# A change to a kernel

A Trainium2 kernel in raw Bass. Each change is traced through the code before it is run; then its result is given, and at the end why.

## The inputs

From the reference program:

~~~python
kernel_name = 'mk_flamingo_gated_d4_seqx_r8_5a6b1c'
~~~

The reference program's inputs, by name, type and shape:

~~~text
x: float32 [8, 56, 256]
ctx_2048: float32 [8, 1500, 256]
mask_BxS2_ik0: int32 [8, 1500]
mask_BxS2_bf1: bool [8, 1500]
g_xattn: float32 [4]
g_ffn: float32 [4]
L0_xattn_Wq: float32 [256, 256]
L0_xattn_bq: float32 [256]
L0_xattn_Wk: float32 [256, 256]
L0_xattn_bk: float32 [256]
L0_xattn_Wv: float32 [256, 256]
L0_xattn_bv: float32 [256]
L0_xattn_Wo: float32 [256, 256]
L0_xattn_bo: float32 [256]
L0_xattn_ln_gamma: float32 [256]
L0_xattn_ln_beta: float32 [256]
L0_xattn_residual_scale: float32 []
L0_ffn_w_gate_router: float32 [8, 256]
L0_ffn_w_gate_proj: float32 [8, 96, 256]
L0_ffn_w_up_proj: float32 [8, 96, 256]
L0_ffn_w_down_proj: float32 [8, 256, 96]
L1_xattn_Wq: float32 [256, 256]
L1_xattn_Wk: float32 [256, 64]
L1_xattn_Wv: float32 [256, 64]
L1_xattn_Wo: float32 [256, 256]
L1_ffn_gate_w: float32 [32, 256]
L1_ffn_Wg: float32 [32, 96, 256]
L1_ffn_Wu: float32 [32, 96, 256]
L1_ffn_Wd: float32 [32, 256, 96]
L2_xattn_Wq: float32 [256, 256]
L2_xattn_Wg: float32 [256, 256]
L2_xattn_bg: float32 [256]
L2_xattn_Wkv: float32 [512, 256]
L2_xattn_Wo: float32 [256, 256]
L2_ffn_W_router: float32 [256, 8]
L2_ffn_We_gate: float32 [8, 256, 176]
L2_ffn_We_up: float32 [8, 256, 176]
L2_ffn_We_down: float32 [8, 176, 256]
L2_ffn_Ws_gate: float32 [256, 352]
L2_ffn_Ws_up: float32 [256, 352]
L2_ffn_Ws_down: float32 [352, 256]
L3_xattn_Wq: float32 [256, 256]
L3_xattn_bq: float32 [256]
L3_xattn_Wkv: float32 [256, 512]
L3_xattn_bkv: float32 [512]
L3_xattn_Wp: float32 [256, 256]
L3_xattn_bp: float32 [256]
L3_ffn_wa: float32 [256, 16]
L3_ffn_rg: float32 [16, 256, 128]
L3_ffn_rgb: float32 [16, 128]
L3_ffn_rw1: float32 [16, 256, 128]
L3_ffn_rb1: float32 [16, 128]
L3_ffn_rw2: float32 [16, 128, 256]
L3_ffn_rb2: float32 [16, 256]
L3_ffn_sg: float32 [2, 256, 128]
L3_ffn_sgb: float32 [2, 128]
L3_ffn_sw1: float32 [2, 256, 128]
L3_ffn_sb1: float32 [2, 128]
L3_ffn_sw2: float32 [2, 128, 256]
L3_ffn_sb2: float32 [2, 256]
~~~

## The kernel

This version passes the check below. Parts that the changes do not touch are left out, as marked.

~~~python
import math
import numpy as np
import concourse.bass as bass
from concourse import mybir
from contextlib import ExitStack
FP32 = mybir.dt.float32
BF16 = mybir.dt.bfloat16
U32 = mybir.dt.uint32
I32 = mybir.dt.int32
U8 = mybir.dt.uint8
ALU = mybir.AluOpType
ACT = mybir.ActivationFunctionType
X_AXIS = mybir.AxisListType.X
XY_AXES = mybir.AxisListType.XY
B, S, D = 8, 56, 256
N_TOK = B * S
TT, NT = 112, 4
T = 1500
# ... lines 19 to 26 left out
class Stage:
# ... lines 28 to 33 left out
    def sem(self, name):
        self.semaphores.append(self.stack.enter_context(self.nc.semaphore(f"{self.name}_{name}")))
        return self.semaphores[-1]
    def sems(self, name, n):
        return [self.sem(f"{name}{k}") for k in range(n)]
# ... lines 39 to 59 left out
def in_order(engine, sem, start=0):
    count = [start]
    def link(instruction):
        count[0] += 1
        instruction.then_inc(sem, 1)
        engine.wait_ge(sem, count[0])
        return count[0]
    return link
# ... lines 68 to 92 left out
def norm_stage(P, k):
    nc = P.nc
    with Stage(nc, f"norm{k}") as st:
# ... lines 96 to 102 left out
        xn_ready, turned_done = st.sem("xn_ready"), st.sems("turned_done", KT)
        block = st.block()
        @block.vector
        def _(dve):
            link = in_order(dve, dve_step)
# ... lines 108 to 132 left out
def ffn_stage(P, k, E, n, F, routing, weight_e, biased=False):
    nc, dram = P.nc, P.dram
    with Stage(nc, f"ffn{k}") as st:
# ... lines 136 to 163 left out
        w_loaded, act_ready, gate_done = st.sems("w_loaded", 2), st.sems("act_ready", 2), st.sems("gate_done", 2)
        up_done, h_ready = st.sems("up_done", 2), st.sems("h_ready", 2)
        down_done, acc_done = st.sems("down_done", 2), st.sems("acc_done", 2)
# ... lines 167 to 221 left out
        def _(act):
# ... lines 223 to 225 left out
            elif routing == "sigmoid":
# ... lines 227 to 240 left out
        def _(dve):
            link = in_order(dve, dve_step)
# ... lines 243 to 253 left out
            else:
# ... lines 255 to 270 left out
                elif routing == "sigmoid":
# ... lines 272 to 330 left out
def xattn0_stage(P):
    nc, dram = P.nc, P.dram
    HH = 8
    with Stage(nc, "xa0") as st:
# ... lines 335 to 337 left out
        mask_i = st.sb("mask_i", [KP, B * KN], I32)
        keep = st.sb("keep", [KP, B * KN])
# ... lines 340 to 343 left out
        ctxT = [st.sb(f"ctxT{s}", [128, KT, T]) for s in range(2)]
        kT = [st.sb(f"kT{s}", [128, 2, T]) for s in range(2)]
# ... lines 346 to 351 left out
        num, den, rden, unit = (st.sb(n, [128, S]) for n in ("num", "den", "rden", "unit"))
# ... lines 353 to 359 left out
        loaded, ctx_loaded = st.sem("loaded"), st.sems("ctx_loaded", 2)
        q_done, q_ready = st.sem("q_done"), st.sem("q_ready")
        proj_done, proj_free = st.sems("proj_done", 2), st.sems("proj_free", 2)
        qblk_ready, att_done = st.sems("qblk_ready", 2), st.sems("att_done", 2)
        score_done, clip_done = st.sems("score_done", 3), st.sems("clip_done", 3)
        exp_done, pv_done, acc_done = st.sems("exp_done", 3), st.sems("pv_done", 3), st.sems("acc_done", 3)
        den_done, taken = st.sem("den_done"), st.sems("taken", 2)
        dve_step, scale_ready = st.sem("dve_step"), st.sems("scale_ready", 2)
# ... lines 368 to 376 left out
        def _(sp):
# ... lines 378 to 382 left out
            with sp.Fori(0, B // 2) as i:
# ... lines 384 to 388 left out
        def _(pe):
# ... lines 390 to 396 left out
            with pe.Fori(0, B // 2) as i:
                for s in range(2):
# ... lines 399 to 414 left out
                    def weigh(m):
# ... lines 416 to 431 left out
                    for m in range(M):
# ... lines 433 to 437 left out
                        if m >= 2:
                            weigh(m - 2)
                        if m == KN + 4:
                            total(0)
                    weigh(M - 2)
                    weigh(M - 1)
                    total(1)
            pe.wait_ge(taken[1], B + 1)
# ... lines 446 to 451 left out
        def _(pool):
            nc.gpsimd.memset(zeros[:], 0.0).then_inc(zeros_ready, 1)
            pool.wait_ge(zeros_ready, 1)
            with pool.Fori(0, B // 2) as i:
# ... lines 456 to 478 left out
        def _(act):
# ... lines 480 to 483 left out
            with act.Fori(0, B // 2) as i:
# ... lines 485 to 504 left out
        def _(dve):
            link = in_order(dve, dve_step)
# ... lines 507 to 509 left out
            with dve.Fori(0, B // 2) as i:
                for s in range(2):
# ... lines 512 to 520 left out
                    def take(h):
# ... lines 522 to 534 left out
                        done(nc.vector.tensor_reduce(den[:], den_m[:].rearrange("p a q -> p q a"), X_AXIS, ALU.add))
                        done(nc.vector.tensor_reduce(num[:], num_m[:].rearrange("p a q -> p q a"), X_AXIS, ALU.add))
                        done(nc.vector.reciprocal(rden[:], den[:]))
                        done(nc.vector.tensor_tensor(unit[:], den[:], rden[:], ALU.mult))
# ... lines 539 to 550 left out
            link = in_order(dve, dve_step, 2 + 9 * 2 * B)
# ... lines 552 to 568 left out
def xattn1_stage(P):
    nc, dram = P.nc, P.dram
    G, HG, GD = 4, 4, 64
    R, NR = 128, 7
    KA = GD + 3
    with Stage(nc, "xa1") as st:
# ... lines 575 to 579 left out
        ctxT = [st.sb(f"ctxT{s}", [128, KT, T]) for s in range(2)]
        kA = [st.sb(f"kA{s}", [KA, T]) for s in range(2)]
        v = [st.sb(f"v{s}", [KP, KN, GD]) for s in range(2)]
        qA = [st.sb(f"qA{s}", [KA, G, HG, S]) for s in range(2)]
        keep = [st.sb(f"keep{s}", [GD + 1, T], U8) for s in range(2)]
        probs = [st.sb(f"probs{r}", [R, T]) for r in range(2)]
        probsT = [st.sb(f"probsT{r}", [KP, KN, R]) for r in range(2)]
        negmax, den, rden = st.sb("negmax", [R, NR]), st.sb("den", [R, NR]), st.sb("rden", [R, NR])
        num_m = st.sb("num_m", [GD, G, HG, S])
        score_ps = st.ps("score", [128, 3, 512])
        turn_ps = [st.ps(f"turn{r}", [128, 512]) for r in range(2)]
        pv_ps = st.ps("pv", [GD, 1024])
        proj_ps = st.ps("proj", [128, 512])
        loaded, ctx_loaded, keep_loaded = st.sem("loaded"), st.sems("ctx_loaded", 2), st.sems("keep_loaded", 2)
        q_done, q_ready = st.sem("q_done"), st.sem("q_ready")
        proj_done, proj_free = st.sem("proj_done"), st.sem("proj_free")
        qA_ready, mask_ready, pv_done = st.sems("qA_ready", 2), st.sems("mask_ready", 2), st.sems("pv_done", 2)
        score_done, max_done, exp_done, norm_done = (st.sem("score_done"), st.sem("max_done"), st.sem("exp_done"),
                                                     st.sem("norm_done"))
        turn_done, turn_free = st.sems("turn_done", 2), st.sems("turn_free", 2)
# ... lines 600 to 607 left out
        def _(sp):
# ... lines 609 to 615 left out
            with sp.Fori(0, B // 2) as i:
# ... lines 617 to 622 left out
        def _(pe):
# ... lines 624 to 632 left out
            with pe.Fori(0, B // 2) as i:
# ... lines 634 to 685 left out
            pe.wait_ge(taken, B + 1)
# ... lines 687 to 692 left out
        def _(pool):
            with pool.Fori(0, B // 2) as i:
# ... lines 695 to 703 left out
        def _(act):
# ... lines 705 to 707 left out
            with act.Fori(0, B // 2) as i:
                for s in range(2):
# ... lines 710 to 723 left out
                    for r in range(NR):
                        act.wait_ge(max_done, NR * b + r + 1)
                        nc.scalar.activation(probs[r % 2][:], score_ps[:, :, 0:KC], ACT.Exp, bias=negmax[:, r:r + 1],
                                             accum_out=den[:, r:r + 1]).then_inc(exp_done, 1)
# ... lines 728 to 731 left out
        def _(dve):
# ... lines 733 to 740 left out
            with dve.Fori(0, B // 2) as i:
                for s in range(2):
# ... lines 743 to 747 left out
                    for r in range(NR):
# ... lines 749 to 755 left out
                        nc.vector.reciprocal(rden[:, r:r + 1], den[:, r:r + 1]).then_inc(dve_step, 1)
# ... lines 757 to 772 left out
def xattn2_stage(P):
    nc, dram = P.nc, P.dram
    with Stage(nc, "xa2") as st:
# ... lines 776 to 781 left out
        ctxT = [st.sb(f"ctxT{s}", [128, KT, T]) for s in range(2)]
# ... lines 783 to 791 left out
        loaded, ctx_loaded = st.sem("loaded"), st.sems("ctx_loaded", 2)
        q_done, q_low, q_exp, gate_done, gate_ready = (st.sem("q_done"), st.sem("q_low"), st.sem("q_exp"),
                                                       st.sem("gate_done"), st.sem("gate_ready"))
        kv_done, low_done, relu_done, exp_done = (st.sems(n, RING) for n in ("kv_done", "low_done", "relu_done", "exp_done"))
        fk_done, used = st.sems("fk_done", RING), st.sems("used", RING)
        v_done = st.sems("v_done", RING)
        sum_done, sum_read, out_done, out_read = st.sems("sum_done", 2), st.sem("sum_read"), st.sem("out_done"), st.sem("out_read")
# ... lines 799 to 804 left out
        def _(sp):
# ... lines 806 to 809 left out
            with sp.Fori(0, B // 2) as i:
# ... lines 811 to 815 left out
        def _(pe):
# ... lines 817 to 825 left out
            with pe.Fori(0, B // 2) as i:
# ... lines 827 to 860 left out
            pe.wait_ge(out_read, B + 1)
# ... lines 862 to 867 left out
        def _(act):
# ... lines 869 to 875 left out
            with act.Fori(0, B // 2) as i:
# ... lines 877 to 886 left out
        def _(dve):
# ... lines 888 to 898 left out
            with dve.Fori(0, B // 2) as i:
# ... lines 900 to 937 left out
def xattn3_stage(P):
    nc = P.nc
    P.kT_dram = nc.dram_tensor("k_parts", (3, D, B, T), BF16).ap()
    P.qT_dram = nc.dram_tensor("q_parts", (3, D, N_TOK), BF16).ap()
    with Stage(nc, "xa3") as keep:
        values = keep.sb("values", [128, B * KN * D])
        P.v32 = values[0:KP].rearrange("p (n d) -> p n d", d=D)
        halves = values[0:KP].bitcast(BF16).rearrange("p (a n) -> p a n", a=4)
        P.v8 = values[0:KP].bitcast(BF16)[:, 0:B * KN * D].rearrange("p (n d) -> p n d", d=D)
# ... lines 947 to 955 left out
def xattn3_keys(P):
    nc, dram = P.nc, P.dram
    KE = KP + 1
    with Stage(nc, "xa3k") as st:
        wkv, bkv = st.sb("wkv", [128, KT, 2 * D]), st.sb("bkv", [128, 2 * D])
        ident16 = st.sb("ident16", [128, 128], BF16)
        ctxT = [st.sb(f"ctxT{s}", [128, KT, T]) for s in range(2)]
# ... lines 963 to 967 left out
        turned = [st.sb(f"turned{h}", [128, T], BF16) for h in range(2)]
# ... lines 969 to 971 left out
        turn_ps = [st.ps(f"turn{h}", [128, 2, 1024], BF16) for h in range(2)]
        loaded, ctx_loaded, ident_ready = st.sem("loaded"), st.sems("ctx_loaded", 2), st.sem("ident_ready")
        kv_done, kv_read = st.sems("kv_done", RING), st.sems("kv_read", RING)
        dve_step, ints_ready, khat_done = st.sem("dve_step"), st.sem("ints_ready"), st.sem("khat_done")
        part_done, rest_done = st.sems("part_done", 3), st.sems("rest_done", 2)
        turn_done, copied, stored = st.sems("turn_done", 2), st.sems("copied", 2), st.sems("stored", 2)
# ... lines 978 to 983 left out
        def steps(engine, batch):
            with engine.Fori(0, B // 2 - 1) as i:
                for s in range(2):
                    batch(2 * i + s, s, 2)
            batch(B - 2, 0, 1)
            batch(B - 1, 1, 0)
        @block.sync
        def _(sp):
# ... lines 992 to 1003 left out
            with sp.Fori(0, B // 2 - 1) as i:
# ... lines 1005 to 1008 left out
            for b in range(B - 2, B):
                store(b)
            for h in range(2):
                sp.wait_ge(stored[h], 16 * 3 * B + 1)
        @block.tensor
        def _(pe):
# ... lines 1015 to 1022 left out
            def turn(b, x):
# ... lines 1024 to 1030 left out
            def batch(b, s, more):
                turns = {5: 0, 9: 1, 11: 2}
                for n in range(KN):
                    if n + RING < KN:
                        if more:
                            project(b + 1, 1 - s, n + RING)
                    elif more == 2:
                        project(b + 2, s, n + RING - KN)
                    if n in turns:
                        turn(b, turns[n])
# ... lines 1041 to 1048 left out
        def _(pool):
# ... lines 1050 to 1052 left out
            def batch(b, s, more):
                pool.wait_ge(part_done[1], b + 1)
                nc.gpsimd.tensor_tensor(kb[s][:], kb[s][:], part[1][:], ALU.subtract).then_inc(rest_done[1], 1)
                if more:
                    khat(b + 1, 1 - s)
            khat(0, 0)
            steps(pool, batch)
        @block.scalar
        def _(act):
            def batch(b, s, more):
                for x, source in enumerate((khat_done, rest_done[0], rest_done[1])):
                    act.wait_ge(source, b + 1)
                    nc.scalar.activation(part[x][:], kb[s][:], ACT.Copy).then_inc(part_done[x], 1)
                    for h in range(2):
                        act.wait_ge(turn_done[h], 3 * b + x + 1)
                        act.wait_ge(stored[h], 16 * (3 * b + x) + 1)
                        nc.scalar.activation(turned[h][:].rearrange("p (a n t) -> p a n t", a=2, n=6),
                                             turn_ps[h][:, :, 0:6 * KE].rearrange("p a (n t) -> p a n t", t=KE)[:, :, :, 0:KP], ACT.Copy)\
                            .then_inc(copied[h], 1)
            steps(act, batch)
        @block.vector
        def _(dve):
            def read(b, s, n):
                dve.wait_ge(kv_done[n % RING], RU * b + n // RING + 1)
                nc.vector.tensor_tensor(kb[s][:, n, :], kv_ps[n % RING][0:KP, 0:D], bkv[0:KP, 0:D], ALU.add)
                nc.vector.tensor_tensor(P.v32[:, bass.ds(b * KN + n, 1), :].rearrange("p o d -> p (o d)"),
                                        kv_ps[n % RING][0:KP, D:2 * D], bkv[0:KP, D:2 * D], ALU.add)\
                    .then_inc(kv_read[n % RING], 1)
            def quantise(b, s, after_another):
                dve.wait_ge(kv_read[RING - 1], RU * b + RU + 1)
                count = [0]
                def done(ins):
                    count[0] += 1
                    ins.then_inc(dve_step, 1)
                    dve.wait_ge(dve_step, 6 * b + count[0] + 1)
                done(nc.vector.tensor_reduce(scale[s][:].rearrange("p n h -> p (n h)"), by_head(kb[s][:]), X_AXIS, ALU.max,
                                             apply_absolute_value=True))
                done(nc.vector.tensor_scalar(scale[s][:], scale[s][:], 1.0 / 127.0, 1e-8, ALU.mult, ALU.max))
                done(nc.vector.reciprocal(inv[s][:], scale[s][:]))
                if after_another:
                    dve.wait_ge(khat_done, b)
                done(nc.vector.tensor_tensor(by_head(ints[:]), by_head(kb[s][:]), wide(inv[s][:]), ALU.mult))
                nc.vector.tensor_scalar(ints[:], ints[:], ROUND, -ROUND, ALU.add, ALU.add).then_inc(ints_ready, 1)
                largest(b, done)
            def largest(b, done):
                done(nc.vector.tensor_reduce(vmax_b[:], P.v32[:, bass.ds(b * KN, KN), :].rearrange("p n d -> p d n"), X_AXIS, ALU.max,
                                             apply_absolute_value=True))
                done(nc.vector.tensor_tensor(P.vmax[:], P.vmax[:], vmax_b[:], ALU.max))
            def batch(b, s, more):
                if more:
                    dve.wait_ge(part_done[2], b + 1)
                for n in range(KN):
                    if more:
                        read(b + 1, 1 - s, n)
                    if n == 7:
                        dve.wait_ge(part_done[0], b + 1)
                        nc.vector.tensor_tensor(kb[s][:], kb[s][:], part[0][:], ALU.subtract).then_inc(rest_done[0], 1)
                if more:
                    quantise(b + 1, 1 - s, True)
            dve.wait_ge(loaded, 32)
            nc.vector.tensor_copy(ident16[:], P.ident[:]).then_inc(ident_ready, 1)
            nc.vector.memset(P.vmax[:], 0.0).then_inc(dve_step, 1)
            for n in range(KN):
                read(0, 0, n)
            quantise(0, 0, False)
            steps(dve, batch)
def xattn3_values_queries(P):
    nc, dram = P.nc, P.dram
    with Stage(nc, "xa3q") as st:
        wq, bq = st.sb("wq", [128, KT, D]), st.sb("bq", [128, D])
        vscaled = [st.sb(f"vscaled{r}", [KP, KN, D]) for r in range(2)]
        vinv, vdiag = st.sb("vinv", [128, 2]), st.sb("vdiag", [128, 2, 128])
        vinv_row = st.sb("vinv_row", [KP, D])
        q, qi, = st.sb("q", [TT, NT, D]), st.sb("qi", [TT, NT, D])
        scale, inv = st.sb("scale", [TT, NT, H]), st.sb("inv", [TT, NT, H])
        part = [st.sb(f"part{x}", [TT, NT, D], BF16) for x in range(3)]
        ident16 = st.sb("ident16", [128, 128], BF16)
        partT = st.sb("partT", [128, 3, 2, N_TOK], BF16)
        q_ps = st.ps("q_ps", [128, NT, D])
        vt_ps, row_ps = st.ps("vt", [128, 512]), st.ps("row", [128, 512])
        turn_ps = [st.ps(f"turn{r}", [128, 1024], BF16) for r in range(2)]
        loaded, q_done, vt_done = st.sem("loaded"), st.sem("q_done"), st.sem("vt_done")
# ... lines 1135 to 1141 stand in the diff
                if b > first:
                    engine.wait_ge(rounded_v[r], b - first)
                engine.tensor_tensor(vscaled[r][:], P.v32[:, b * KN:(b + 1) * KN, :],
                                     vinv_row[:].unsqueeze(1).broadcast_to([KP, KN, D]), ALU.mult).then_inc(scaled_v[r], 1)
                engine.wait_ge(scaled_v[r], b - first + 1)
                if r:
                    engine.wait_ge(scaled_v[0], b // 2 + 1)
                engine.tensor_scalar(P.v8[:, b * KN:(b + 1) * KN, :], vscaled[r][:], ROUND, -ROUND, ALU.add, ALU.add).then_inc(rounded_v[r], 1)
        @block.sync
        def _(sp):
            sp.dma_start(wq[:], dram["x3_wq"].rearrange("(c p) n -> p c n", p=128)).then_inc(loaded, 16)
            sp.dma_start(bq[:], dram["x3_bq"]).then_inc(loaded, 16)
            for x in range(3):
                sp.wait_ge(copied, 2 * x + 2)
                sp.dma_start(P.qT_dram[x].rearrange("(h p) t -> p h t", p=128), partT[:, x]).then_inc(stored, 16)
            sp.wait_ge(stored, 48)
        @block.tensor
        def _(pe):
            load_wait(pe, loaded, 2)
            for j in range(NT):
                for c in range(KT):
                    last = nc.tensor.matmul(q_ps[0:TT, j, :], P.xnT[:, c, j * TT:(j + 1) * TT], wq[:, c, :],
                                            start=(c == 0), stop=(c == KT - 1))
            last.then_inc(q_done, 1)
            pe.wait_ge(parts_done, 1)
            for x in range(3):
                for h in range(2):
                    k = 2 * x + h
                    if k >= 2:
                        pe.wait_ge(copied, k - 1)
                    for j in range(NT):
                        last = nc.tensor.transpose(turn_ps[k % 2][:, j * TT:(j + 1) * TT], part[x][:, j, h * 128:(h + 1) * 128],
                                                   ident16[0:TT, 0:TT])
                    last.then_inc(turn_done, 1)
            for h in range(2):
                last = nc.tensor.transpose(vt_ps[:, h * KP:(h + 1) * KP], P.vmax[:, h * 128:(h + 1) * 128], P.ident[0:KP, 0:KP])
            last.then_inc(vt_done, 1)
            pe.wait_ge(diag_done, 1)
            for h in range(2):
                last = nc.tensor.matmul(row_ps[0:KP, h * 128:(h + 1) * 128], P.ones[:, 0:KP], vdiag[:, h, :], start=True, stop=True)
            last.then_inc(row_done, 1)
        @block.scalar
        def _(act):
            for k in range(6):
                act.wait_ge(turn_done, k + 1)
                nc.scalar.activation(partT[:, k // 2, k % 2, :], turn_ps[k % 2][:, 0:N_TOK], ACT.Copy).then_inc(copied, 1)
        @block.vector
        def _(dve):
            link = in_order(dve, dve_step)
            load_wait(dve, loaded, 2)
            nc.vector.tensor_copy(ident16[:], P.ident[:])
            dve.wait_ge(q_done, 1)
            link(nc.vector.tensor_tensor(q[:], q_ps[0:TT], bq[0:TT, :].unsqueeze(1).broadcast_to([TT, NT, D]), ALU.add))
            link(nc.vector.tensor_scalar(q[:], q[:], 0.25, None, ALU.mult))
            def groups(t):
                return t.rearrange("p j (h e) -> p (j h) e", e=HD)
            def wide(t):
                return t.rearrange("p j h -> p (j h)").unsqueeze(2).broadcast_to([TT, NT * H, HD])
            link(nc.vector.tensor_reduce(scale[:].rearrange("p j h -> p (j h)"), groups(q[:]), X_AXIS, ALU.max, apply_absolute_value=True))
            link(nc.vector.tensor_scalar(scale[:], scale[:], 1.0 / 127.0, 1e-8, ALU.mult, ALU.max))
            link(nc.vector.reciprocal(inv[:], scale[:]))
            link(nc.vector.tensor_tensor(groups(qi[:]), groups(q[:]), wide(inv[:]), ALU.mult))
            link(nc.vector.tensor_scalar(qi[:], qi[:], ROUND, -ROUND, ALU.add, ALU.add))
            link(nc.vector.tensor_tensor(groups(q[:]), groups(qi[:]), wide(scale[:]), ALU.mult))
            for x in range(2):
                link(nc.vector.tensor_copy(part[x][:], q[:]))
                link(nc.vector.tensor_tensor(q[:], q[:], part[x][:], ALU.subtract))
            nc.vector.tensor_copy(part[2][:], q[:]).then_inc(parts_done, 1)
            dve.wait_ge(vt_done, 1)
            link(nc.vector.tensor_reduce(P.v_scale[:], vt_ps[:, 0:2 * KP].rearrange("p (h t) -> p h t", h=2), X_AXIS, ALU.max))
            link(nc.vector.tensor_scalar(P.v_scale[:], P.v_scale[:], 1.0 / 127.0, 1e-8, ALU.mult, ALU.max))
            link(nc.vector.reciprocal(vinv[:], P.v_scale[:]))
            for h in range(2):
                last = nc.vector.tensor_scalar(vdiag[:, h, :], P.ident[:], vinv[:, h:h + 1], None, ALU.mult)
            last.then_inc(diag_done, 1)
            dve.wait_ge(row_done, 1)
            nc.vector.tensor_copy(vinv_row[:], row_ps[0:KP, 0:D]).then_inc(inv_ready, 1)
            dve.wait_ge(inv_ready, 1)
            quantise(nc.vector, 0, 0, VB)
        @block.gpsimd
        def _(pool):
            pool.wait_ge(inv_ready, 1)
            quantise(nc.gpsimd, 1, VB, B)
def attend_order(*streams):
    return [(name, k) for _, name, k in sorted((first + k * step, name, k) for name, count, first, step in streams for k in range(count))]
def xattn3_attend(P):
    nc, dram = P.nc, P.dram
    NK = B * KN
    CHUNK = 2 * KC
    NC = B * T // CHUNK
    NA = NT * NC
    NG = NK // 3
    PER_A, PER_G = NA // 2, NG // 2
    QUARTERS = 4
# ... lines 1236 to 1246 stand in the diff
        qB = [st.sb(f"qB{s}", [128, N_TOK], BF16) for s in range(2)]
        vpad = P.vpad
        zeros, ones16 = st.sb("zeros", [KP, N_TOK], BF16), st.sb("ones16", [KP, HD], BF16)
        ident16 = st.sb("ident16", [128, 128], BF16)
        e = [st.sb(f"e{r}", [KP, 3, N_TOK]) for r in range(2)]
        r8 = [st.sb(f"r8{r}", [KP, 3, N_TOK], BF16) for r in range(2)]
        negmax, esum = ([st.sb(f"{n}{s}", [TT, NT, NC]) for s in range(2)] for n in ("negmax", "esum"))
        diff, corr = st.sb("diff", [TT, NT, NC]), st.sb("corr", [TT, NT, NC])
        negm, m_rest = st.sb("negm", [TT, NT]), st.sb("m_rest", [TT, NT])
        m_parts = st.sb("m_parts", [TT, NT, MROWS], BF16)
        den, rden_h = st.sb("den", [TT, NT]), st.sb("rden_h", [TT, NT])
        ln255 = st.sb("ln255", [128, 1])
        first_ps = [st.ps(f"first{p}", [128, 2, 512]) for p in range(2)]
# ... lines 1260 to 1266 stand in the diff
        keys_scored, keys_exp = st.sem("keys_scored"), st.sem("keys_exp")
        split_done, mT_done, m_ready = st.sem("split_done"), st.sem("mT_done"), st.sem("m_ready")
        diff_done, corr_done = st.sem("diff_done"), st.sem("corr_done")
        round_done, pv_done = st.sems("round_done", 2), st.sems("pv_done", 2)
        dve_step, half_done, half_read = st.sem("dve_step"), st.sem("half_done"), st.sem("half_read")
        pool_step = st.sem("pool_step")
        st.start_at_one(first_summed, keys_exp, round_done, pv_done)
        block = st.block()
        @block.sync
        def _(sp):
            def load_queries(t, loaded, row):
                for g in range(6):
                    sp.dma_start(t[g * HD:(g + 1) * HD, :], P.qT_dram[Q_PART[g], bass.ds(row, HD), :]).then_inc(loaded, 16)
            def load_keys(s, quarter, row):
                b0, nb = quarter * B // QUARTERS, B // QUARTERS
                for g in range(6):
                    sp.dma_start(kS[s][g * HD:(g + 1) * HD, b0 * T:(b0 + nb) * T].rearrange("p (b t) -> p b t", b=nb),
                                 P.kT_dram[K_PART[g], bass.ds(row, HD), b0:b0 + nb, :]).then_inc(k_loaded[s][quarter], 16)
            for s in range(2):
                load_queries(qA[s], qA_loaded[s], s * HD)
                for quarter in range(QUARTERS):
                    load_keys(s, quarter, s * HD)
                load_queries(qB[s], qB_loaded[s], s * HD)
            with sp.Fori(0, H // 2 - 1) as i:
                for s in range(2):
                    h = 2 * i + s
                    sp.wait_ge(first_scored[1], PER_A * h + PER_A)
                    load_queries(qA[s], qA_loaded[s], (h + 2) * HD)
                    for quarter in range(QUARTERS):
                        sp.wait_ge(keys_scored, NG * h + GQ * (quarter + 1))
                        load_keys(s, quarter, (h + 2) * HD)
                    load_queries(qB[s], qB_loaded[s], (h + 2) * HD)
        @block.gpsimd
# ... lines 1300 to 1305 stand in the diff
            for s in range(2):
                nc.gpsimd.tensor_tensor(vpad[s][:, :, s * HD:(s + 1) * HD], P.v8[:, :, s * HD:(s + 1) * HD], ones_wide, ALU.mult)\
                    .then_inc(vpad_ready[s], 1)
            with pool.Fori(0, H // 2 - 1) as i:
                for s in range(2):
                    h = 2 * i + s
                    pool.wait_ge(pv_done[1], PER_G * h + PER_G + 1)
                    nc.gpsimd.tensor_tensor(vpad[s][:, :, bass.ds(i % 4 * (2 * HD) + s * HD, HD)], P.v8[:, :, 0:HD], P.v8[:, :, 0:HD],
                                            ALU.subtract).then_inc(pool_step, 1)
                    pool.wait_ge(pool_step, 3 + h + 1)
                    nc.gpsimd.tensor_tensor(vpad[s][:, :, bass.ds((i + 1) % 4 * (2 * HD) + s * HD, HD)], P.v8[:, :, bass.ds((h + 2) * HD, HD)],
                                            ones_wide, ALU.mult).then_inc(vpad_ready[s], 1)
        @block.tensor
        def _(pe):
            def first(h, s, hs, a):
                p, c, j = a % 2, a // NT, a % NT
                if a == 0:
                    pe.wait_ge(qA_loaded[s], 96 * hs + 96)
                if a % (NA // QUARTERS) == 0:
                    pe.wait_ge(k_loaded[s][a // (NA // QUARTERS)], 96 * hs + 96)
                pe.wait_ge(first_summed[p], PER_A * h + a // 2 + 1)
                for k in range(2):
                    t0 = c * CHUNK + k * KC
                    last = nc.tensor.matmul(first_ps[p][0:TT, k, 0:KC], qA[s][:, j * TT:(j + 1) * TT],
                                            kS[s][:, t0:t0 + KC], start=True, stop=True)
                last.then_inc(first_scored[p], 1)
            def turn(h):
                pe.wait_ge(split_done, h + 1)
                pe.wait_ge(keys_exp, NG * h + 1)
                for j in range(NT):
                    last = nc.tensor.transpose(mT_ps[:, j * TT:(j + 1) * TT], m_parts[:, j, :], ident16[0:TT, 0:TT])
                last.then_inc(mT_done, 1)
            def keys(h, s, hs, g):
                if g == 0:
                    pe.wait_ge(m_ready, h + 1)
                    pe.wait_ge(qB_loaded[s], 96 * hs + 96)
                pe.wait_ge(keys_exp, NG * h + g + 1)
                for k in range(3):
                    t0 = (3 * g + k) * KP
                    last = nc.tensor.matmul(keys_ps[0:KP, k, 0:N_TOK], kS[s][:, t0:t0 + KP], qB[s][:], start=True, stop=True)
                last.then_inc(keys_scored, 1)
            def weigh(h, s, hs, g):
                if g == 0:
                    pe.wait_ge(vpad_ready[s], hs + 1)
                pe.wait_ge(round_done[g % 2], PER_G * h + g // 2 + 2)
                for k in range(3):
                    last = nc.tensor.matmul(out_ps[:, 0:N_TOK], vpad[s][:, 3 * g + k, :], r8[g % 2][:, k, :],
                                            start=False, stop=False, skip_group_check=True)
                last.then_inc(pv_done[g % 2], 1)
            def head(i, s, more=2):
# ... lines 1356 to 1365 stand in the diff
                        keys(h, s, i, k + 2)
                    elif what == "keys" and more:
                        keys(*following, k + 2 - NG)
# ... lines 1369 to 1382 stand in the diff
                nc.tensor.matmul(out_ps[:, 0:N_TOK], zeros[:, 0:128], zeros[:], start=True, stop=False, skip_group_check=True)
                with pe.Fori(4 * half, 4 + 3 * half) as i:
                    for s in range(2):
                        head(i, s)
                if half:
                    head(H // 2 - 1, 0, more=1)
                    head(H // 2 - 1, 1, more=0)
                nc.tensor.matmul(out_ps[:, 0:N_TOK], zeros[:, 0:128], zeros[:], start=False, stop=True, skip_group_check=True)\
                    .then_inc(half_done, 1)
        @block.scalar
        def _(act):
            def first(h, s, a):
                p, c, j = a % 2, a // NT, a % NT
                act.wait_ge(max_done, NA * h + a + 1)
                nc.scalar.activation(first_ps[p][0:TT, :, 0:KC], first_ps[p][0:TT, :, 0:KC], ACT.Exp,
                                     bias=negmax[s][:, j, c:c + 1], accum_out=esum[s][:, j, c:c + 1]).then_inc(first_summed[p], 1)
            def rows(h, s):
                act.wait_ge(mT_done, h + 1)
                nc.scalar.activation(qB[s][QROWS:QROWS + MROWS, :], mT_ps[:, 0:N_TOK], ACT.Copy).then_inc(m_ready, 1)
            def correction(h):
                act.wait_ge(diff_done, h + 1)
                nc.scalar.activation(corr[:], diff[:], ACT.Exp).then_inc(corr_done, 1)
            def exponential(h, g):
                act.wait_ge(keys_scored, NG * h + g + 1)
                act.wait_ge(round_done[g % 2], PER_G * h + g // 2 + 1)
                nc.scalar.activation(e[g % 2][:], keys_ps[0:KP, :, 0:N_TOK], ACT.Exp, bias=ln255[0:KP, :]).then_inc(keys_exp, 1)
            def head(i, s, more=2):
                h = 2 * i + s
                for what, k in attend_order(*ACT_ORDER):
                    if what == "exp":
                        exponential(h, k)
                    elif what == "first" and k + AHEAD < NA and more:
                        first(h + 1, 1 - s, k + AHEAD)
                    elif what == "first" and k + AHEAD >= NA and more == 2:
                        first(h + 2, s, k + AHEAD - NA)
                    elif what == "rows" and more:
                        rows(h + 1, 1 - s)
                    elif what == "corr" and more:
                        correction(h + 1)
            act.wait_ge(prep, 1)
            for a in range(NA):
                first(0, 0, a)
            for a in range(AHEAD):
                first(1, 1, a)
                if a == 0:
                    rows(0, 0)
                    correction(0)
            for half in range(2):
                with act.Fori(4 * half, 4 + 3 * half) as i:
                    for s in range(2):
                        head(i, s)
                if half:
                    head(H // 2 - 1, 0, more=1)
                    head(H // 2 - 1, 1, more=0)
        @block.vector
        def _(dve):
            def first(h, s, a):
                p, c, j = a % 2, a // NT, a % NT
                dve.wait_ge(first_scored[p], PER_A * h + a // 2 + 1)
                nc.vector.tensor_reduce(negmax[s][:, j, c:c + 1], first_ps[p][0:TT, :, 0:KC], XY_AXES, ALU.max, negate=True)\
                    .then_inc(max_done, 1)
            def split(h, s):
                steps = [0]
                def done(ins):
                    steps[0] += 1
                    ins.then_inc(dve_step, 1)
                    dve.wait_ge(dve_step, 8 * h + steps[0])
                dve.wait_ge(max_done, NA * h + NA)
                done(nc.vector.tensor_reduce(negm[:], negmax[s][:], X_AXIS, ALU.min))
                done(nc.vector.tensor_copy(m_parts[:, :, 0], negm[:]))
                done(nc.vector.tensor_tensor(m_rest[:], negm[:], m_parts[:, :, 0], ALU.subtract))
                done(nc.vector.tensor_copy(m_parts[:, :, 1], m_rest[:]))
                done(nc.vector.tensor_tensor(m_rest[:], m_rest[:], m_parts[:, :, 1], ALU.subtract))
                nc.vector.tensor_copy(m_parts[:, :, 2], m_rest[:]).then_inc(split_done, 1)
                nc.vector.tensor_tensor(diff[:], negm[:].unsqueeze(2).broadcast_to([TT, NT, NC]), negmax[s][:], ALU.subtract)\
                    .then_inc(diff_done, 1)
            def denominators(h, s):
                steps = [5]
                def done(ins):
                    steps[0] += 1
                    ins.then_inc(dve_step, 1)
                    dve.wait_ge(dve_step, 8 * h + steps[0])
                dve.wait_ge(corr_done, h + 1)
                done(nc.vector.tensor_tensor(corr[:], corr[:], esum[s][:], ALU.mult))
                done(nc.vector.tensor_reduce(den[:], corr[:], X_AXIS, ALU.add))
                done(nc.vector.reciprocal(rden_h[:], den[:]))
                nc.vector.tensor_scalar(P.rden[:, :, bass.ds(h, 1)].rearrange("p j o -> p (j o)"), rden_h[:], 1.0 / 255.0, None, ALU.mult)
            def rounded(h, g):
                dve.wait_ge(keys_exp, NG * h + g + 2)
                dve.wait_ge(pv_done[g % 2], PER_G * h + g // 2 + 1)
                nc.vector.tensor_scalar(r8[g % 2][:], e[g % 2][:], ROUND, -ROUND, ALU.add, ALU.add).then_inc(round_done[g % 2], 1)
            def head(i, s, more=2):
                h = 2 * i + s
                for what, k in attend_order(*DVE_ORDER):
                    if what == "round":
                        rounded(h, k)
                    elif what == "first" and k + AHEAD < NA and more:
                        first(h + 1, 1 - s, k + AHEAD)
                    elif what == "first" and k + AHEAD >= NA and more == 2:
                        first(h + 2, s, k + AHEAD - NA)
                    elif what == "split" and more:
# ... lines 1484 to 1491 stand in the diff
            nc.vector.memset(ln255[:], math.log(255.0))
            nc.vector.tensor_copy(ident16[:], P.ident[:]).then_inc(prep, 1)
            for a in range(NA):
                first(0, 0, a)
            split(0, 0)
            for a in range(AHEAD):
                first(1, 1, a)
            denominators(0, 0)
            for half in range(2):
                with dve.Fori(4 * half, 4 + 3 * half) as i:
                    for s in range(2):
                        head(i, s)
                if half:
                    head(H // 2 - 1, 0, more=1)
                    head(H // 2 - 1, 1, more=0)
                dve.wait_ge(half_done, half + 1)
                nc.vector.tensor_scalar(P.oT[:, half, :], out_ps[:, 0:N_TOK], P.v_scale[:, half:half + 1], None, ALU.mult).then_inc(half_read, 1)
def xattn3_out(P):
    nc, dram = P.nc, P.dram
    with Stage(nc, "xa3o") as st:
        wp, bp = st.sb("wp", [128, 2, D]), st.sb("bp", [128, D])
        wide = st.sb("wide", [TT, NT, D])
        delta = st.sb("delta", [TT, NT, D])
        turn_ps = [st.ps(f"turn{h}", [128, 512]) for h in range(2)]
        o_ps = st.ps("o", [128, NT, D])
        loaded, wide_done, turn_done, oT_ready, o_done = (
            st.sem(n) for n in ("loaded", "wide_done", "turn_done", "oT_ready", "o_done"))
        dve_step = st.sem("dve_step")
        block = st.block()
        @block.sync
        def _(sp):
            sp.dma_start(wp[:], dram["x3_wp"].rearrange("(c p) n -> p c n", p=128)).then_inc(loaded, 16)
            sp.dma_start(bp[:], dram["x3_bp"]).then_inc(loaded, 16)
        @block.tensor
        def _(pe):
            pe.wait_ge(wide_done, 1)
            for h in range(2):
                for j in range(NT):
                    last = nc.tensor.transpose(turn_ps[h][:, j * TT:(j + 1) * TT], wide[:, j, h * 128:(h + 1) * 128],
                                               P.ident[0:TT, 0:TT])
                last.then_inc(turn_done, 1)
            load_wait(pe, loaded, 2)
            pe.wait_ge(oT_ready, 2)
            for j in range(NT):
                for h in range(2):
                    last = nc.tensor.matmul(o_ps[0:TT, j, :], P.oT[:, h, j * TT:(j + 1) * TT], wp[:, h, :],
                                            start=(h == 0), stop=(h == 1))
            last.then_inc(o_done, 1)
        @block.vector
        def _(dve):
            link = in_order(dve, dve_step)
            nc.vector.tensor_copy(wide[:].rearrange("p j (h e) -> p (j h) e", e=HD),
                                  P.rden[:].rearrange("p j h -> p (j h)").unsqueeze(2).broadcast_to([TT, NT * H, HD])).then_inc(wide_done, 1)
            for h in range(2):
                dve.wait_ge(turn_done, h + 1)
                nc.vector.tensor_tensor(P.oT[:, h, :], P.oT[:, h, :], turn_ps[h][:, 0:N_TOK], ALU.mult).then_inc(oT_ready, 1)
            dve.wait_ge(o_done, 1)
            link(nc.vector.tensor_tensor(delta[:], o_ps[0:TT], bp[0:TT, :].unsqueeze(1).broadcast_to([TT, NT, D]), ALU.add))
            nc.vector.scalar_tensor_tensor(P.x[:], delta[:], P.gates[0:TT, 3:4], P.x[:], ALU.mult, ALU.add)
def finish_stage(P):
    with Stage(P.nc, "finish") as st:
        stored = st.sem("stored")
        block = st.block()
        @block.sync
        def _(sp):
            sp.dma_start(P.out.rearrange("(j p) d -> p j d", p=TT), P.x[:]).then_inc(stored, 16)
            sp.wait_ge(stored, 16)
def build_program(nc, dram, out):
    P = Program(nc, dram, out)
    with ExitStack() as stack:
        def sb(name, shape, dt=FP32):
            return stack.enter_context(nc.sbuf_tensor("s_" + name, shape, dt))
        P.x, P.xn = sb("x", [TT, NT, D]), sb("xn", [TT, NT, D])
        P.xnT = sb("xnT", [128, KT, N_TOK])
        P.ident, P.ones = sb("ident", [128, 128]), sb("ones", [128, 128])
        P.head_mask, P.iota = sb("head_mask", [128, 8]), sb("iota", [128, 32])
        P.gates = sb("gates", [128, 9])
        setup_stage(P)
        stages = [
# ... lines 1571 to 1586 left out
def laid_out(i):
# ... lines 1588 to 1590 left out
    def rows(a):
        return np.broadcast_to(a, (128, a.size))
    def halves(a):
        return a.reshape(2, 128).T
# ... lines 1595 to 1600 left out
    d["g_xattn"], d["g_ffn"] = rows(i["g_xattn"]), rows(i["g_ffn"])
    d["rs"] = rows(i["L0_xattn_residual_scale"].reshape(1))
    for n, s in (("wq", "Wq"), ("wk", "Wk"), ("wv", "Wv"), ("wo", "Wo")):
        d[f"x0_{n}"] = i[f"L0_xattn_{s}"].T
    d["x0_bq"], d["x0_bk"] = halves(i["L0_xattn_bq"]), halves(i["L0_xattn_bk"])
    for n, s in (("bv", "bv"), ("bo", "bo"), ("gamma", "ln_gamma"), ("beta", "ln_beta")):
        d[f"x0_{n}"] = rows(i[f"L0_xattn_{s}"])
    d["mask0"] = i["mask_BxS2_ik0"].reshape(B * KN, KP).T
# ... lines 1609 to 1613 left out
    d["f0_router"] = i["L0_ffn_w_gate_router"].T
    d["f0_w_in"] = gate_up(tr(i["L0_ffn_w_gate_proj"]), tr(i["L0_ffn_w_up_proj"]))
    d["f0_w_down"] = tr(i["L0_ffn_w_down_proj"])
    d["f1_router"] = i["L1_ffn_gate_w"].T
# ... lines 1618 to 1644 left out
    d["x1_k_rows"] = np.stack([np.arange(T, dtype=np.float32), np.ones(T, np.float32)])
    d["x2_wq"], d["x2_wg"], d["x2_wkv"], d["x2_wo"] = (i[f"L2_xattn_{s}"].T for s in ("Wq", "Wg", "Wkv", "Wo"))
# ... lines 1647 to 1650 left out
    d["x3_bq"], d["x3_bp"], d["x3_bkv"] = rows(i["L3_xattn_bq"]), rows(i["L3_xattn_bp"]), rows(i["L3_xattn_bkv"])
    return {k: A(v) for k, v in d.items()}
def kernel(**inputs):
# ... lines 1654 to 1661 left out
    return got.results[0]["out"].reshape(B, S, D)
~~~

## The check

Each version is built for the chip and then run in the instruction-level simulator with its race detector on. The run must end, and the outputs must be finite and agree with the reference within bounds. A version can fail by a data race, a semaphore race, a deadlock, NaN or inf, wrong values, a read of memory that it has not written, or a refusal by the build. The simulator fills memory that was never written with NaN and refuses most reads of bytes that still belong to an earlier tile.

## Change 1, to the kernel above

~~~diff
--- before.py
+++ after.py
@@ -1135,7 +1135,7 @@
         diag_done, row_done, dve_step, inv_ready = (st.sem(n) for n in ("diag_done", "row_done", "dve_step", "inv_ready"))
         scaled_v, rounded_v = st.sems("scaled_v", 2), st.sems("rounded_v", 2)
         parts_done, turn_done, copied, stored = st.sem("parts_done"), st.sem("turn_done"), st.sem("copied"), st.sem("stored")
-        VB = 6
+        VB = 7
         block = st.block()
         def quantise(engine, r, first, end):
             for b in range(first, end):
@@ -1236,11 +1236,11 @@
     GQ = NG // QUARTERS
     QROWS, MROWS = 6 * HD, 3
     K_PART, Q_PART = (0, 0, 0, 1, 1, 2), (0, 1, 2, 0, 1, 0)
-    AHEAD = 4
+    AHEAD, PE_AHEAD = 4, 7
     A_STEP = NG / NA
-    PE_ORDER = [("first", NA, -0.3, A_STEP), ("keys", NG, 1.55, 1.0), ("weigh", NG, 2.1, 1.0), ("turn", 1, 31.54, 1.0)]
-    ACT_ORDER = [("first", NA, 0.3, A_STEP), ("exp", NG, 0.0, 1.0), ("rows", 1, 31.7, 1.0), ("corr", 1, 30.1, 1.0)]
-    DVE_ORDER = [("first", NA, -0.8, A_STEP), ("round", NG, 0.85, 1.0), ("split", 1, 29.6, 1.0), ("den", 1, 31.3, 1.0)]
+    PE_ORDER = [("first", NA, 2.0, A_STEP), ("keys", NG, 1.55, 1.0), ("weigh", NG, 2.4, 1.0), ("turn", 1, 31.24, 1.0)]
+    ACT_ORDER = [("first", NA, 0.4, A_STEP), ("exp", NG, 0.0, 1.0), ("rows", 1, 31.7, 1.0), ("corr", 1, 30.1, 1.0)]
+    DVE_ORDER = [("first", NA, -0.2, A_STEP), ("round", NG, 0.85, 1.0), ("split", 1, 29.6, 1.0), ("den", 1, 31.6, 1.0)]
     with Stage(nc, "xa3a") as st:
         kS = [st.sb(f"kS{s}", [128, B * T], BF16) for s in range(2)]
         qA = [st.sb(f"qA{s}", [128, N_TOK], BF16) for s in range(2)]
@@ -1260,7 +1260,7 @@
         keys_ps = st.ps("keys", [128, 3, 512])
         out_ps = st.ps("out", [128, 512])
         mT_ps = keys_ps[QROWS:QROWS + MROWS, 0, :].bitcast(BF16)
-        prep, vpad_ready = st.sem("prep"), st.sems("vpad_ready", 2)
+        prep, ones_rows, vpad_ready = st.sem("prep"), st.sem("ones_rows"), st.sems("vpad_ready", 2)
         qA_loaded, qB_loaded = st.sems("qA_loaded", 2), st.sems("qB_loaded", 2)
         k_loaded = [st.sems(f"k_loaded{s}_", QUARTERS) for s in range(2)]
         first_scored, first_summed, max_done = st.sems("first_scored", 2), st.sems("first_summed", 2), st.sem("max_done")
@@ -1300,6 +1300,9 @@
         def _(pool):
             link = in_order(pool, pool_step)
             ones_wide = ones16[:].unsqueeze(1).broadcast_to([KP, NK, HD])
+            fill = in_order(pool, ones_rows)
+            fill(nc.gpsimd.memset(kS[0][QROWS:, B * T // 2:], 1.0))
+            fill(nc.gpsimd.memset(kS[1][QROWS:, :], 1.0))
             link(nc.gpsimd.memset(ones16[:], 1.0))
             for s in range(2):
                 link(nc.gpsimd.memset(vpad[s], 0.0))
@@ -1356,10 +1359,10 @@
                 h = 2 * i + s
                 following, then = (h + 1, 1 - s, i + s), (h + 2, s, i + 1)
                 for what, k in attend_order(*PE_ORDER):
-                    if what == "first" and k + AHEAD < NA and more:
-                        first(*following, k + AHEAD)
-                    elif what == "first" and k + AHEAD >= NA and more == 2:
-                        first(*then, k + AHEAD - NA)
+                    if what == "first" and k + PE_AHEAD < NA and more:
+                        first(*following, k + PE_AHEAD)
+                    elif what == "first" and k + PE_AHEAD >= NA and more == 2:
+                        first(*then, k + PE_AHEAD - NA)
                     elif what == "turn" and more:
                         turn(h + 1)
                     elif what == "keys" and k + 2 < NG:
@@ -1369,14 +1372,20 @@
                     elif what == "weigh":
                         weigh(h, s, i, k)
             pe.wait_ge(prep, 1)
+            pe.wait_ge(ones_rows, 1)
             for a in range(NA):
                 first(0, 0, 0, a)
+            pe.wait_ge(ones_rows, 2)
             for a in range(AHEAD):
                 first(1, 1, 0, a)
                 if a == 1:
                     turn(0)
-            for g in range(2):
-                keys(0, 0, 0, g)
+            keys(0, 0, 0, 0)
+            for a in range(AHEAD, AHEAD + 2):
+                first(1, 1, 0, a)
+            keys(0, 0, 0, 1)
+            for a in range(AHEAD + 2, PE_AHEAD):
+                first(1, 1, 0, a)
             for half in range(2):
                 if half:
                     pe.wait_ge(half_read, 1)
@@ -1484,8 +1493,8 @@
                         split(h + 1, 1 - s)
                     elif what == "den" and more:
                         denominators(h + 1, 1 - s)
+            nc.vector.memset(kS[0][QROWS:, :B * T // 2], 1.0)
             for s in range(2):
-                nc.vector.memset(kS[s][QROWS:, :], 1.0)
                 nc.vector.memset(qA[s][QROWS:, :], 0.0)
                 nc.vector.memset(qB[s][QROWS:, :], 0.0)
             nc.vector.memset(zeros[:], 0.0)
~~~

### Trace

1. Hunks in order.
- `VB = 7`: DVE quantises batches 0..6 and Pool quantises batch 7, over `P.v32`/`P.v8`, `scaled_v`, `rounded_v`.
- `PE_AHEAD = 7` joins `AHEAD = 4`; the three ORDER lists get new offsets.
- New semaphore `ones_rows`.
- Pool fills `kS[0][96:, 6000:]` and `kS[1][96:, :]`.
- PE `head` uses `PE_AHEAD` for `first` (`first_ps`, `first_scored`, `first_summed`).
- PE prologue waits on `ones_rows` and interleaves `keys` with `first(1,1,0,4..6)`.
- DVE fills only `kS[0][96:, :6000]`.

2. `VB`: does a v8 write destroy a v32 batch not yet scaled? A v32 batch is 12·256·4 = 12288 bytes and a v8 batch is 6144, so v8[b] lands on v32[b//2]. DVE scales b//2 before it writes v8[b], with its own `scaled_v` wait. Pool's b=7 lands on v32[3], and `engine.wait_ge(scaled_v[0], b // 2 + 1)` waits for 4, so DVE batches 0..3 are scaled. DVE's v8[6] ends at byte 43008, below v32[7] at 86016. Closed.

3. Ones rows: who writes them before the first read? `first(0,0,0,a)` reads all of `kS[0]`. DVE fills columns 0..5999 ahead of `prep`, and Pool fills 6000..11999 under the first `fill`. PE waits `prep` 1 and `ones_rows` 1. `kS[1]` is read only after `pe.wait_ge(ones_rows, 2)`. The DMA writes rows 0..95, disjoint from 96..127. `fill` waits after each increment, so the values 1 and 2 come from one ordered source. `pool_step` still receives three `link` increments, which matches `3 + h + 1`. A bf16 memset of SBUF starting at partition 96 is plain work for Pool. Closed.

4. Constants: H=16, NA=48, NG=32, PER_A=24, PER_G=16, A_STEP=2/3. `first_summed` starts at one. PE `first(h, a)` waits `first_summed[a%2] >= 24h + a//2 + 1`, so it needs ACT's `first(h, a-2)`. That needs `max_done` from DVE's `first(h, a-2)`.

5. Prologue. PE issues `first(1,1,0,0..3)` with `turn(0)` after a=1. `keys(0,0,0,0)` needs `m_ready` 1, which ACT `rows(0,0)` supplies after its first(1,0). `first(1,4)` needs `first_summed[0] >= 27`: 1+24+2, reached with a=2. `first(1,5)` needs a=3. `keys 1` needs exp 0, which is ACT's first item of head 0. `first(1,6)` needs a=4: DVE head 0 begins with its k=0 item, a=4, at -0.2, and ACT does it at 0.4. The prologue completes.

6. Steady state: do the new orders form a cycle? In list time PE first A is at 2A/3-2.667, DVE at 2A/3-2.867, ACT at 2A/3-2.267. Keys g is at g-0.45, exp g at g, round g at g+0.85, weigh g at g+2.4. Shift the queues by PE 0, ACT -0.2, DVE +0.25. The main edges are then positive: PE first to DVE 0.05, DVE to ACT 0.15, ACT to PE A+2 1.13, keys to exp 0.25, exp to next keys 0.75, round to weigh 1.30, weigh to round+2 0.70. `turn` to `rows` has 0.26, `rows` (31.7) to the next keys 0 (31.55) 0.05, `diff` to `corr` 0.05. At a head seam round 31 (31.85) precedes the next DVE first (31.8), which leaves that first still ahead of ACT's. Ordinary heads run.

7. Buffers under the longer lead: could `first(h+2, 0..6)` read stale `kS[s]`? These items need `k_loaded[s][0]` at the next 96, issued after keys 0..7 of head h. Indices up to 6 stay in quarter 0 (12 per quarter), and `qA_loaded` is waited at a=0. The load of `qA[s]` is released by `first_scored[1] >= 24h+24`. Closed.

8. The seam between halves is not an ordinary head boundary. After the first `Fori`, DVE runs `dve.wait_ge(half_done, half + 1)` before any item of head 8. PE increments `half_done` by the closing zeros matmul, after all of head 7. Does PE head 7 need anything DVE does in head 8?

9. Last trip of the first half: i=3, s=1, h=7, `then = (9, 1, 4)`. PE firsts k=41..47 give `first(9, 0..6)`. The k=47 item stands at 2.0+31.33 = 33.33, before weigh 31 at 33.4, so it precedes the closing matmul. It waits `first_summed[0] >= 24·9 + 3 + 1 = 220`. The value is 1 + 216 from heads 0..8, plus one for each even a of head 9, so a=0, 2 and 4 must be summed.

10. ACT and DVE still use `AHEAD = 4`. Their head 7 ends with k=47, which is a = 47+4-48 = 3. ACT supplies a=0 and a=2 only, leaving `first_summed[0]` at 219. `first(9, 4)` is the k=0 item of head 8 on both. ACT may run on: exp(8,0) needs keys(8,0), already issued, and head 7's rounds. It then stops at `max_done >= 48·9 + 4 + 1 = 437`, while DVE has given 48·9 + 4 = 436.

11. The loop: PE waits for 220 from ACT; ACT waits for max 437 from DVE; DVE waits for `half_done` 1 from PE, behind PE's blocked item. The Trainium skill says ScalarE and VectorE queues are strict FIFO and TensorE's MATMULs stay in program order, so nothing can pass. With the old lead of 4, PE's last item was a=3 and needed only a=1, so this seam was open before.

12. Weighing: the ones rows and value split close, and steady heads have positive slack. The seam cycle is set by fixed counts, holds on every schedule, and arrives after eight heads. The forecast is a hang at the end of the first half, PE stopped at `first(9, 6)`.

Verdict before the run: it deadlocks (chance of passing: 3 in 100).

### Result

The version deadlocked.

~~~text
DeadlockException: Deadlock detected!
simulate(): machine quiescent with 18 timeline(s) still parked — deadlock:
  Core 0: PE waits for ACT, ACT waits for DVE, DVE waits for PE.
  The program has branches, so an instruction said to be still to come may never run.
  Core 0: PE is stuck at I-8693 (Matmult, kernel.py:1332): xa3a_first_summed0 (Sem234) is 219 and must be >= 220. ACT I-11445 (Activation, kernel.py:1406) would add 1, but ACT is stuck at it; 69 more instructions w
~~~

## Trying a fix

Steps 9 to 11 found it: PE's Matmult is `first(9, 6)`, with `first_summed[0]` at 219 instead of 220, and ACT's stuck Activation is `first(9, 4)`. ACT and DVE must reach a=4 before the seam, so `AHEAD` must be at least `PE_AHEAD - 2`.

~~~diff
--- before.py
+++ after.py
@@ -1237,9 +1237,9 @@
     QROWS, MROWS = 6 * HD, 3
     K_PART, Q_PART = (0, 0, 0, 1, 1, 2), (0, 1, 2, 0, 1, 0)
-    AHEAD, PE_AHEAD = 4, 7
+    AHEAD, PE_AHEAD = 5, 7
     A_STEP = NG / NA
     PE_ORDER = [("first", NA, 2.0, A_STEP), ("keys", NG, 1.55, 1.0), ("weigh", NG, 2.4, 1.0), ("turn", 1, 31.24, 1.0)]
-    ACT_ORDER = [("first", NA, 0.4, A_STEP), ("exp", NG, 0.0, 1.0), ("rows", 1, 31.7, 1.0), ("corr", 1, 30.1, 1.0)]
-    DVE_ORDER = [("first", NA, -0.2, A_STEP), ("round", NG, 0.85, 1.0), ("split", 1, 29.6, 1.0), ("den", 1, 31.6, 1.0)]
+    ACT_ORDER = [("first", NA, 0.4 + A_STEP, A_STEP), ("exp", NG, 0.0, 1.0), ("rows", 1, 31.7, 1.0), ("corr", 1, 30.1, 1.0)]
+    DVE_ORDER = [("first", NA, -0.2 + A_STEP, A_STEP), ("round", NG, 0.85, 1.0), ("split", 1, 29.6, 1.0), ("den", 1, 31.6, 1.0)]
     with Stage(nc, "xa3a") as st:
         kS = [st.sb(f"kS{s}", [128, B * T], BF16) for s in range(2)]
~~~

Head 7 now ends with a=4 on DVE and ACT, so `first_summed[0]` reaches 220 without head 8. The added `A_STEP` keeps every item's list time. One new risk is ACT doing `first(h+2, 4)` before `exp(h+1, 0)`. PE issues that first at 32.0, before `keys(h+1, 1)` at 32.55, so no cycle forms there. In the prologue, `first(1, 6)` finds a=4 supplied. A hidden value or race fault remains possible. Chance of passing: 91 in 100.

The patched version passed the check.

The run confirms that the program gets past the seam with leads of 7 on PE and 5 on ACT and DVE; it was not run on a chip. This cures the fault: ACT and DVE now do a=4 before the barrier, and PE's lead of 7 stays. `AHEAD` also drives PE's prologue, so `first(1, 4)` now precedes `keys(0, 0, 0, 0)` and `range(AHEAD + 2, PE_AHEAD)` is empty. That gives up part of the prologue's interleaving. No run tested the offsets alone.

## Why change 1 failed

The rule comes from the code's waits. With two `first_ps` buffers, a first on PE needs ACT's first two items back. DVE's wait on `half_done` bars it from prefetching more until PE has closed the half, so PE may lead by at most `AHEAD + 2`. Before the change all three led by 4, which kept that margin.

A chip would hang too. The Trainium skill's PSUM page gives strict FIFO for ScalarE and VectorE and program order for MATMULs, so nothing passes the waits.

The trace in hindsight. The forecast was right. Steps 8 to 11 decided it, and the message bears out their counts and their loop.

One phrase is loose. Step 12 says the cycle "arrives after eight heads", which holds for DVE and ACT but not for PE. PE is still inside head 7, the eighth, with weigh 31 not issued; DVE and ACT have finished head 7, and ACT is stuck at a head-8 item.

Step 4's NA=48 rests on KC, whose line is left out; 500 follows from three KC slices holding T=1500, and the message's counts fit it. Reaching head 9 bears out steps 5 and 6 up to the stop. The patched version keeps the `VB = 7` and ones-row edits and passes, which settles those doubts for the simulator.

To carry over. When one engine's software-pipeline lead is raised past the others', count its last prefetched item at every mid-run barrier: here it may exceed their lead by no more than the two buffers. Slack inside ordinary iterations does not cover that seam.
